# A change to a kernel

A Trainium2 kernel in raw Bass. Each change is traced through the code before it is run; then its result is given, and at the end why.

## The inputs

From the reference program:

~~~python
kernel_name = 'mk_early_fusion_d2_tok_img256_r4_ecc6dc'
~~~

The reference program's inputs, by name, type and shape:

~~~text
x: float32 [8, 1, 1024, 64]
txt: float32 [8, 32, 64]
L0_tok_d_gamma_batched: float32 [1024, 1024]
L0_tok_Wq: float32 [64, 64]
L0_tok_bq: float32 [64]
L0_tok_Wk: float32 [64, 64]
L0_tok_bk: float32 [64]
L0_tok_Wv: float32 [64, 64]
L0_tok_bv: float32 [64]
L0_tok_Wo: float32 [64, 64]
L0_tok_bo: float32 [64]
L0_tok_prelu_a: float32 []
L0_attn_qkv_w: float32 [64, 192]
L0_attn_qkv_b: float32 [192]
L0_attn_proj_w: float32 [64, 64]
L0_attn_proj_b: float32 [64]
L0_attn_rpb_table: float32 [127, 8]
L0_ffn_gate_w: float32 [64, 16]
L0_ffn_gate_b: float32 [16]
L0_ffn_w1: float32 [16, 64, 128]
L0_ffn_b1: float32 [16, 128]
L0_ffn_w2: float32 [16, 128, 64]
L0_ffn_b2: float32 [16, 64]
L0_ffn_gamma: float32 [64]
L0_ffn_beta: float32 [64]
L1_attn_Wq: float32 [64, 64]
L1_attn_Wkv: float32 [128, 64]
L1_attn_Wproj: float32 [64, 64]
L1_attn_bproj: float32 [64]
L1_ffn_ln1_w: float32 [64]
L1_ffn_ln2_w: float32 [64]
L1_ffn_wq: float32 [64, 64]
L1_ffn_wk: float32 [32, 64]
L1_ffn_wv: float32 [32, 64]
L1_ffn_wo: float32 [64, 64]
L1_ffn_router_w: float32 [8, 64]
L1_ffn_w1: float32 [8, 170, 64]
L1_ffn_w2: float32 [8, 64, 170]
L1_ffn_w3: float32 [8, 170, 64]
~~~

## The kernel

This version passes the check below. Parts that the changes do not touch are left out, as marked.

~~~python
from contextlib import ExitStack
import numpy as np
import concourse.bass as bass
from concourse import mybir
F32 = mybir.dt.float32
BF16 = mybir.dt.bfloat16
U32 = mybir.dt.uint32
ALU = mybir.AluOpType
ACT = mybir.ActivationFunctionType
AX = mybir.AxisListType
P = 128
B = 8
# ... lines 13 to 26 left out
        self.nc, self.ctx, self.const, self.stage = nc, ctx, const, stage
# ... lines 28 to 108 left out
def keep_busy(pe, const, bank, n):
    eye = const["eye16"]
    for _ in range(n):
        pe.matmul(bank.rearrange("p (a b) -> p a b", b=P), eye[:, :], eye[:, :].unsqueeze(1).broadcast_to([P, 4, P]),
                  start=True, stop=True)
# ... lines 114 to 136 left out
def arrived(eng, sems, b, par, n=1):
    eng.wait_ge(sems[par], (b // 2 + 1) * 16 * n if isinstance(b, int) else (b - par) * 8 * n + 16 * n)
def token_mix(nc, a, const, ps, h_out):
# ... lines 140 to 144 left out
    with ExitStack() as ctx:
# ... lines 146 to 161 left out
        names = ("w_in", "gt_mm", "gt_cp", "gt_cp_act", "wv_mm", "wv_cp", "xt_mm", "xt_cp", "q_mm", "q_made", "k_mm",
                 "k_made", "v_mm", "v_made", "s_mm", "g_made", "pv_mm", "y_cp", "neg_made", "y_act",
                 "yt_mm", "res_made", "stored", "txt_out")
        S = dict(zip(names, nm.sems(*names)))
# ... lines 166 to 217 left out
        def _(pe):
# ... lines 219 to 226 left out
            def queries(b, par):
                pe.wait_ge(S["xt_cp"], b + 1)
# ... lines 229 to 320 left out
        def _(act):
# ... lines 322 to 324 left out
            def x_turned(b):
                at_least(act, S["v_mm"], b)
                act.wait_ge(S["xt_mm"], b + 1)
                act.activation(xT[:, :], ps[:, SIDE, :], ACT.Identity).then_inc(S["xt_cp"], 1)
# ... lines 329 to 420 left out
def heads_prep(nc, a, const, ps, h_in, qt_d, kt_d, v_d, vt_d):
    H, D = 8, 8
    R = 64
    with ExitStack() as ctx:
# ... lines 425 to 444 left out
        (w_in, w_scaled, zeroed, ones_set, t_in, t_split, consts_set, st_made, agg_made, var_made, tail_set, half_set,
         rstd_made, xn_made, xt_mm, xt_cp, qkv_mm, hi_made, rest_made, qmid_made, kmid_made, low_made, qt_mm, qt_cp, kt_cp,
         tail_cp, vt_made, q_out, k_out, vt_out) = nm.sems(
            "w_in", "w_scaled", "zeroed", "ones_set", "t_in", "t_split", "consts_set", "st_made", "agg_made",
            "var_made", "tail_set", "half_set", "rstd_made", "xn_made", "xt_mm", "xt_cp", "qkv_mm", "hi_made", "rest_made",
            "qmid_made", "kmid_made", "low_made", "qt_mm", "qt_cp", "kt_cp", "tail_cp", "vt_made", "q_out", "k_out", "vt_out")
# ... lines 451 to 494 left out
        def fetch(sp):
            sp.wait_ge(tail_set, 1)
            load(sp, 0, 0)
            sp.dma_start(w[0:C, :], a["L0_attn_qkv_w"]).then_inc(w_in, 16)
            sp.dma_start(w[C:C + 1, :], a["L0_attn_qkv_b"].rearrange("(o c) -> o c", o=1)).then_inc(w_in, 16)
            sp.dma_start(t126[:, :], a["L0_attn_rpb_table"][126:127, :].broadcast_to([P, H])).then_inc(t_in, 16)
            load(sp, 1, 1)
        const["early"][const["building"], "dve"] = {1: lambda dve: measure(dve, 0, 0), 2: lambda dve: norm(dve, 0, 0)}
        yield fetch
        @block.sync
        def _(sp):
            enter(sp, const, "sp")
            first_loads(sp, const)
            for b in range(2):
                sp.wait_ge(cen_made, b + 1)
                load(sp, b + 2, b)
            def store_turned(b, par):
                sp.wait_ge(qt_cp, b * 4 + 4)
                apart(sp, const)
                sp.wait_ge(tail_cp, b * 2 + 2)
                sp.dma_start(qt_d[bass.ds(b, 1)].rearrange("b u p n -> p (b u) n"), qT[:, :, :]).then_inc(q_out, 16)
                sp.wait_ge(kt_cp, b * 4 + 4)
                sp.dma_start(kt_d[bass.ds(b, 1)].rearrange("b u p n -> p (b u) n"), kT[:, par, :, :]).then_inc(k_out, 16)
            for b in range(B):
                par = b % 2
                if b == 4:
                    ahead(sp, const)
                if b > 0:
                    store_turned(b - 1, 1 - par)
                sp.wait_ge(hi_made, (b + 1) * NB)
                sp.wait_ge(vt_made, b + 1)
                sp.dma_start(v_d[bass.ds(b, 1)].rearrange("b p n -> (b p) n"),
                             v[:, par, :, :, :, :].rearrange("p u t s d -> p (u t s d)")).then_inc(v_out[par], 16)
                sp.dma_start(vt_d[bass.ds(b, 1)].rearrange("b p n -> p (b n)"), vt[:, :, :].rearrange("p h d -> p (h d)")).then_inc(vt_out, 16)
                if b + 4 < B:
                    sp.wait_ge(cen_made, b + 3)
                    load(sp, b + 4, par)
            store_turned(B - 1, (B - 1) % 2)
        @block.gpsimd
        def _(pool):
            enter(pool, const, "pool")
            pool.memset(h[:, :, FULL, :], 0.0).then_inc(tail_set, 1)
            pool.memset(half[:, :], -0.5).then_inc(half_set, 1)
            for x in (*qs, *ks):
                pool.memset(x, 0.0).then_inc(stack_zeroed, 1)
            pool.wait_ge(half_set, 1)
            def root(b):
                pool.wait_ge(var_made, b + 1)
                pool.tensor_tensor(rstd[:, :], var[:, :], half[:, :], ALU.pow).then_inc(rstd_made, 1)
                pool.wait_ge(rstd_made, b + 1)
            pool.memset(v[:, :, :, :, :, D:D + 1].rearrange("p b u t s o -> p (b u t s) o"), 1.0).then_inc(ones_set, 1)
            pool.wait_ge(stack_zeroed, 4)
            for i in range(2):
                pool.memset(ks[i].rearrange("p t (h r) -> p t h r", r=R)[:, :, :, 0:3], 1.0).then_inc(ones_set, 1)
                pool.memset(qs[i].rearrange("p t (h r) -> p t h r", r=R)[:, :, :, 3:6], 1.0).then_inc(ones_set, 1)
            root(0)
            pool.wait_ge(ones_set, 7)
            tidy(pool, const)
            root(1)
            for b in range(0, B):
                if b == 0:
                    root(2)
                for m in range(NB):
                    n = tiles(m)
                    pool.wait_ge(rest_made, b * 2 * NB + 2 * m + 1)
                    apart(pool, const)
                    src = rest[:, m, 0, 0:n * C].rearrange("p (a d) -> p a d", d=D)
                    pool.tensor_copy(parts(qs[b % 2], m, 3, 2), src.unsqueeze(2).broadcast_to([P, n * H, 2, D]))\
                        .then_inc(qmid_made, 1)
                pool.wait_ge(qmid_made, (b + 1) * NB)
                if b + 3 < B:
                    root(b + 3)
        @block.tensor
        def _(pe):
            enter(pe, const, "pe")
            pe.wait_ge(zeroed, 2)
            pe.wait_ge(w_in, 32)
            pe.wait_ge(w_scaled, 1)
            pe.wait_ge(consts_set, 6)
            def turn(b):
# ... lines 575 to 580 stand in the diff
                        mm = pe.transpose(ps[0:C, c, (t % 4) * P:(t % 4 + 1) * P], xn[:, t, :], const["eye"][:, :])
# ... lines 582 to 597 stand in the diff
                    if c >= 3:
                        if c % 2:
                            pe.wait_ge(qt_cp, b * 4 + (c - 3) // 2 + 1)
                        else:
                            pe.wait_ge(kt_cp, b * 4 + (c - 3) // 2 + 1)
                    if c < 8:
                        src, u = (ks[par] if c % 2 else qs[par]), c // 2
                        for t in range(FULL):
                            mm = pe.transpose(bank[c % 3][:, t * P:(t + 1) * P], src[:, t, u * P:(u + 1) * P],
                                              const["eye16"][:, :])
                    else:
                        apart(pe, const)
                        for s, src in enumerate((qs[par], ks[par])):
                            for u in range(4):
                                o = (4 * s + u) * TT
                                mm = pe.transpose(bank[c % 3][:, o:o + TT], src[0:TT, FULL, u * P:(u + 1) * P],
                                                  const["eye16"][0:TT, 0:TT])
                    mm.then_inc(qt_mm, 1)
            turn(0)
            heads(0)
            turn(1)
            for b in range(B):
                if b + 1 < B:
                    heads(b + 1)
                if b + 2 < B:
                    turn(b + 2)
                stacks(b, b % 2)
        @block.scalar
        def _(act):
            enter(act, const, "act")
            act.wait_ge(ones_set, 7)
            def copy_turned(b, chunks=range(3)):
                at_least(act, qkv_mm, b * NB)
                for c in chunks:
                    n = min(4, NT - 4 * c) * P
                    act.wait_ge(xt_mm, b * 3 + c + 1)
                    act.activation(xT[0:C, 4 * c * P:4 * c * P + n], ps[0:C, c, 0:n], ACT.Identity).then_inc(xt_cp, 1)
            def high(b, par, m):
                n = tiles(m)
                act.wait_ge(qkv_mm, b * NB + m + 1)
                for j in range(n):
                    for s, (x, slot0, step) in enumerate(((qs[par], 0, 1), (ks[par], 1, 2))):
                        src = ps[:, 3 + m, j * 3 * C + s * C:j * 3 * C + (s + 1) * C].rearrange("p (h d) -> p h d", d=D)
                        dst = parts(x, m, slot0, 3, step)[:, j * H:(j + 1) * H, :, :]
                        act.activation(dst, src.unsqueeze(2).broadcast_to([P, H, 3, D]), ACT.Identity)
                src = ps[:, 3 + m, 0:n * 3 * C].rearrange("p (t c) -> p t c", c=3 * C)[:, :, 2 * C:3 * C]\
                    .rearrange("p t (u s d) -> p t u s d", s=2, d=D)
                for s in range(2):
                    mm = act.activation(v[:, par, :, 2 * m:2 * m + n, s, 0:D].rearrange("p u t d -> p t u d"),
                                        src[:, :, :, s, :], ACT.Identity)
                mm.then_inc(hi_made, 1)
            def copy_keys(b, par, u):
                at_least(act, k_out, (b - 1) * 16)
                act.wait_ge(qt_mm, b * 9 + 2 * u + 2)
                act.activation(kT[:, par, u, 0:TX], ps[:, (2 * u + 1) % 3, :].bitcast(BF16), ACT.Identity).then_inc(kt_cp, 1)
            def step(b, par):
                at_least(act, qt_mm, (b - 1) * 9)
                at_least(act, v_out[par], b // 2 * 16)
                for m in range(NB):
                    high(b, par, m)
                    if b > 0 and m < 4:
                        copy_keys(b - 1, 1 - par, m)
                act.wait_ge(vt_out, b * 16)
                for s in range(2):
                    mm = act.activation(vt[s * TT:(s + 1) * TT, s:H:2, 0:D],
                                        ps[s * TT:(s + 1) * TT, 3 + NB - 1, 2 * C:3 * C]
                                        .rearrange("p (h d) -> p h d", d=D)[:, s:H:2, :], ACT.Identity)
                mm.then_inc(vt_made, 1)
                for m in range(NB):
                    n = tiles(m)
                    act.wait_ge(rest_made, b * 2 * NB + 2 * m + 2)
                    src = rest[:, m, 1, 0:n * C].rearrange("p (a d) -> p a d", d=D)
                    act.activation(parts(ks[par], m, 2, 2, 2), src.unsqueeze(2).broadcast_to([P, n * H, 2, D]), ACT.Identity)\
                        .then_inc(kmid_made, 1)
                if b + 2 < B:
                    copy_turned(b + 2)
            copy_turned(0)
            copy_turned(1)
            for b in range(B):
                step(b, b % 2)
# ... lines 678 to 680 left out
        def _(dve):
# ... lines 682 to 703 left out
            def low(b, m):
                n = tiles(m)
                for s, (x, got, slot, has) in enumerate(((qs[b % 2], 5, 5, 3), (ks[b % 2], 0, 0, 2))):
                    dve.wait_ge((qmid_made, kmid_made)[s], b * NB + m + 1)
                    dve.tensor_tensor(parts(x, m, slot, 1)[:, :, 0, :],
                                      rest[:, m, s, 0:n * C].rearrange("p (a d) -> p a d", d=D),
                                      parts(x, m, has, 1)[:, :, 0, :], ALU.subtract).then_inc(low_made, 1)
            def difference(b, par, m):
# ... lines 712 to 715 left out
                for s, (x, has) in enumerate(((qs[par], 0), (ks[par], 1))):
                    at_least(dve, low_made, (b - 1) * 2 * NB + 2 * m + s + 1)
# ... lines 718 to 758 left out
def attend_causal(nc, a, const, ps, qt_d, kt_d, v_d, vt_d, o_d):
# ... lines 760 to 767 left out
    RING, MRING, QT = 4, 3, 3
# ... lines 769 to 785 left out
    AHEAD, BETWEEN = 9, 3
# ... lines 787 to 1068 left out
def attend_heads(nc, a, const, ps, qt_d, kt_d, v_d, vt_d, o_d, corner):
# ... lines 1070 to 1085 left out
    AHEAD, BETWEEN = 9, 3
# ... lines 1087 to 1405 left out
def project(nc, a, const, ps, stage, heads, D, o_d, w_in_d, bias_d, res_d, h_out, least=None):
# ... lines 1407 to 1410 left out
    with ExitStack() as ctx:
# ... lines 1412 to 1422 left out
        S = dict(zip(("w_in", "b_made", "sum_made", "ot_mm", "den_made", "rden_made", "att_made", "xt_mm", "xt_cp", "y_mm",
                      "hn_made"),
                     nm.sems("w_in", "b_made", "sum_made", "ot_mm", "den_made", "rden_made", "att_made", "xt_mm", "xt_cp",
# ... lines 1426 to 1430 left out
        FRONT, XT, Y = (0, 6), 2, 4
# ... lines 1432 to 1438 left out
            arrived_heads(eng, b)
            at_least(eng, S["sum_made" if NO == 2 else "ot_mm"], b - OB + 1)
            for r0, r1 in parts:
                eng.dma_start(o[r0:r1, b % OB, :, :], o_d[bass.ds(b, 1), :, r0:r1, :].rearrange("b e r n -> r (b e) n"))\
                    .then_inc(o_in[b % OB], 16)
        def sums_in(eng, b):
            eng.wait_ge(o_in[b % OB], 16 * len(parts) * (b // OB + 1))
        def load_rows(sp, b):
            bi = bass.ds(b, 1)
            x = b % RB
            at_least(sp, S["hn_made"], (b - RB + 1) * 2)
            sp.dma_start(res[:, x, 0:FULL, :], res_b[bi, 0:TX, :].rearrange("b (t p) c -> p (b t) c", p=P)).then_inc(res_in[x], 16)
            sp.dma_start(res[0:TT, x, FULL, :], res_b[bi, TX:N, :].rearrange("b n c -> (b n) c")).then_inc(res_in[x], 16)
        def rows_in(eng, b):
            eng.wait_ge(res_in[b % RB], 32 * (b // RB + 1))
        def fetch(sp):
            load(sp, 0)
            for r in (0, C):
                sp.dma_start(w[r:r + C, :], w_in_d).then_inc(S["w_in"], 16)
            if bias_d is not None:
                sp.dma_start(bias[:, :], bias_d.rearrange("(o c) -> o c", o=1).broadcast_to([P, C])).then_inc(S["w_in"], 16)
            load_rows(sp, 0)
            load(sp, 1)
            load_rows(sp, 1)
        def ready(sp, b):
            if b > 0:
                sp.wait_ge(stored[1 - b % 2], 32 * ((b - 1) // 2 + 1))
            sp.wait_ge(stored[b % 2], 32 * (b // 2 + 1))
        const["ready_of"][const["building"]] = ready
        yield fetch
        @block.sync
        def _(sp):
            enter(sp, const, "sp")
            first_loads(sp, const)
            def store(b, par):
                bi = bass.ds(b, 1)
                sp.wait_ge(S["hn_made"], b * 2 + 2)
                sp.dma_start(out_b[bi, 0:TX, :].rearrange("b (t p) c -> p (b t) c", p=P), hn[:, par, 0:FULL, :]).then_inc(stored[par], 16)
                sp.dma_start(out_b[bi, TX:N, :].rearrange("b n c -> (b n) c"), hn[0:TT, par, FULL, :]).then_inc(stored[par], 16)
            load_rows(sp, 2)
            for b in range(B):
                if b + 3 < B:
                    load_rows(sp, b + 3)
                if b == B - 3:
                    ahead(sp, const)
                store(b, b % 2)
        @block.gpsimd
        def _(pool):
            enter(pool, const, "pool")
            def add_parts(b, par):
                sums_in(pool, b)
                at_least(pool, S["ot_mm"], b - 1)
                pool.tensor_tensor(osum[:, par, :], o[:, b % OB, 0, :], o[:, b % OB, 1, :], ALU.add).then_inc(S["sum_made"], 1)
                pool.wait_ge(S["sum_made"], b + 1)
            def add_bias(b):
                x = b % RB
                rows_in(pool, b)
                pool.tensor_tensor(res[:, x, 0:FULL, :], res[:, x, 0:FULL, :], bias[:, :].unsqueeze(1)
                                   .broadcast_to([P, FULL, C]), ALU.add).then_inc(S["b_made"], 1)
                pool.wait_ge(S["b_made"], b * 2 + 1)
                pool.tensor_tensor(res[0:TT, x, FULL, :], res[0:TT, x, FULL, :], bias[0:TT, :], ALU.add)\
                    .then_inc(S["b_made"], 1)
                pool.wait_ge(S["b_made"], b * 2 + 2)
            if NO == 2:
                add_parts(0, 0)
            tidy(pool, const)
            if bias_d is not None:
                pool.wait_ge(S["w_in"], 48)
            for b in range(B):
                if NO == 2 and b + 1 < B:
                    add_parts(b + 1, (b + 1) % 2)
                if bias_d is not None:
                    add_bias(b)
            pool.wait_ge(S["ot_mm"], B)
        @block.tensor
        def _(pe):
            enter(pe, const, "pe")
            def front(b, par):
                if NO == 2:
                    pe.wait_ge(S["sum_made"], b + 1)
# ... lines 1519 to 1525 stand in the diff
                                      const["eye"][0:HR, 0:HR])
# ... lines 1527 to 1533 stand in the diff
                    mm = pe.transpose(ps[:, XT, m * P:(m + 1) * P], att[:, par, 2 * m:2 * m + 2, :].rearrange("p s c -> p (s c)"),
                                      const["eye"][:, :])
                mm.then_inc(S["xt_mm"], 1)
                pe.wait_ge(S["att_made"], b * 3 + 3)
# ... lines 1538 to 1544 stand in the diff
                        mm = pe.matmul(ps[:, Y + s, m * C:(m + 1) * C], xT[s * C:(s + 1) * C, par, m * P:(m + 1) * P],
                                       w[s * C:(s + 1) * C, :], start=True, stop=True)
                pe.wait_ge(S["xt_cp"], b * 2 + 2)
                pe.matmul(ps[0:TT, Y, PAIRS * C:(PAIRS + 1) * C], xT[0:C, par, BANK:BANK + TT], w[0:C, :], start=True, stop=True)\
                    .then_inc(S["y_mm"], 1)
            pe.wait_ge(S["w_in"], 16 * (2 if bias_d is None else 3))
            front(0, 0)
            for b in range(B):
                if b + 1 < B:
                    front(b + 1, (b + 1) % 2)
                turn(b, b % 2)
                if b > 0:
                    back(b - 1, (b - 1) % 2)
            back(B - 1, (B - 1) % 2)
        @block.scalar
        def _(act):
            enter(act, const, "act")
            load(act, 2)
            for b in range(B):
                par = b % 2
                if b + 3 < B:
                    load(act, b + 3)
                at_least(act, S["y_mm"], b - 1)
                act.wait_ge(S["xt_mm"], b * 2 + 1)
                act.activation(xT[:, par, 0:BANK], ps[:, XT, :], ACT.Identity).then_inc(S["xt_cp"], 1)
                act.wait_ge(S["xt_mm"], b * 2 + 2)
                act.activation(xT[0:C, par, BANK:BANK + TT], ps[0:C, XT + 1, 0:TT], ACT.Identity).then_inc(S["xt_cp"], 1)
        @block.vector
        def _(dve):
            enter(dve, const, "dve")
            def front(b, par):
                dve.wait_ge(S["ot_mm"], b + 1)
                at_least(dve, S["xt_mm"], (b - 1) * 2)
                gots = [ps[0:rows(t0), FRONT[par] + t0 // 7, (t0 % 7) * HR:(t0 % 7 + t1 - t0) * HR].rearrange("p (a d) -> p a d", d=DV)
                        for t0, t1 in SPAN]
                srcs = [got[:, :, D] for got in gots]
                if least is not None:
                    for i, (t0, t1) in enumerate(SPAN):
                        safe = den[0:rows(t0), par, t0:t1, :].rearrange("p t h -> p (t h)")
                        dve.tensor_scalar(safe, srcs[i], least, None, ALU.max).then_inc(S["den_made"], 1)
                        srcs[i] = safe
                for i, (t0, t1) in enumerate(SPAN):
                    if least is not None:
                        dve.wait_ge(S["den_made"], b * 3 + i + 1)
                    dve.reciprocal(rden[0:rows(t0), par, t0:t1, :].rearrange("p t h -> p (t h)"), srcs[i]).then_inc(S["rden_made"], 1)
                for i, (t0, t1) in enumerate(SPAN):
                    n = rows(t0)
                    dve.wait_ge(S["rden_made"], b * 3 + i + 1)
                    dve.tensor_tensor(att[0:n, par, t0:t1, :].rearrange("p t (h d) -> p (t h) d", d=D), gots[i][:, :, 0:D],
                                      rden[0:n, par, t0:t1, :].rearrange("p t h -> p (t h)").unsqueeze(2)
                                      .broadcast_to([n, (t1 - t0) * heads, D]), ALU.mult).then_inc(S["att_made"], 1)
            def back(b, par):
                if bias_d is not None:
                    dve.wait_ge(S["b_made"], b * 2 + 2)
                else:
                    rows_in(dve, b)
                if b >= 2:
                    dve.wait_ge(stored[par], 32 * (b // 2))
                dve.wait_ge(S["y_mm"], b + 1)
                dve.tensor_tensor(hn[:, par, 0:FULL, :].rearrange("p (m s) c -> p s m c", s=2),
                                  ps[:, Y:Y + 2, 0:PAIRS * C].rearrange("p s (m c) -> p s m c", c=C),
                                  res[:, b % RB, 0:FULL, :].rearrange("p (m s) c -> p s m c", s=2), ALU.add).then_inc(S["hn_made"], 1)
                dve.tensor_tensor(hn[0:TT, par, FULL, :], ps[0:TT, Y, PAIRS * C:(PAIRS + 1) * C], res[0:TT, b % RB, FULL, :], ALU.add)\
                    .then_inc(S["hn_made"], 1)
            front(0, 0)
            for b in range(B):
                if b + 1 < B:
                    front(b + 1, (b + 1) % 2)
                if b > 0:
                    back(b - 1, (b - 1) % 2)
                if b == B - 4:
                    early(dve, const, "dve", 0)
                if b >= B - 2:
                    early(dve, const, "dve", b - B + 3)
            back(B - 1, (B - 1) % 2)
        yield ready
MT = 6
MN = MT * P
MK = B * N // MN
EN = MN // 2
def relu_units(nc, a, const, ps, stage, h_in, h_out, gate_w, gate_b, w1_d, b1_d, w2_d, b2_d, wg_d):
# ... lines 1626 to 1629 left out
    XN, XT, RING, AHEAD = 4, 3, 8, 5
# ... lines 1631 to 1637 left out
    with ExitStack() as ctx:
# ... lines 1639 to 1656 left out
        x1 = nm.sb("x1", [P, XT, EN])
# ... lines 1658 to 1689 left out
        S = dict(zip(names, nm.sems(*names)))
# ... lines 1691 to 1866 left out
        def _(pe):
# ... lines 1868 to 1877 left out
            def logits(j):
                side_free("logits", j)
                for t in range(MT // 2):
                    mm = pe.matmul(ps[:, SIDE, t * 2 * E:(t + 1) * 2 * E], x1[:, j % XT, t * P:(t + 1) * P],
# ... lines 1882 to 1936 left out
        def _(act):
            enter(act, const, "act")
            def turned(j):
                act.wait_ge(S["side_mm"], use_no["t0", j] + 1)
                if j >= XT:
                    act.wait_ge(S["gx_made"], (j - XT + 1) * PAIRS)
                act.activation(x1[:, j % XT, :], ps[:, SIDE, 0:EN], ACT.Identity).then_inc(S["side_read"], 1)
# ... lines 1944 to 1972 left out
        def _(dve):
# ... lines 1974 to 2016 left out
            def gated(m):
# ... lines 2018 to 2022 left out
                dve.tensor_tensor(gx[:, m % 2, :, :], x1[:, j % XT, :].unsqueeze(1).broadcast_to([P, 2, EN]),
# ... lines 2024 to 2138 left out
        S = dict(zip(names, nm.sems(*names)))
# ... lines 2140 to 2466 left out
def linear_attn(nc, a, const, ps, h_in, o_d):
    H, D = 8, 8
    DV = D + 1
    with ExitStack() as ctx:
# ... lines 2471 to 2491 left out
        names = ("w_in", "zeroed", "ones_set", "st_made", "agg_made", "var_made", "half_set", "rstd_made",
                 "xn_made", "xt_mm", "xt_cp", "kv_mm", "q_mm", "kneg_made", "qneg_made", "kexp_made", "qexp_made",
                 "kf_made", "qf_made", "va_made", "cx_mm", "cb_made", "o_mm", "o_cp")
        S = dict(zip(names, nm.sems(*names)))
# ... lines 2496 to 2571 left out
        def _(pe):
# ... lines 2573 to 2583 left out
            def step(b, par, first, last):
                for t in range(NT):
                    pe.wait_ge(S["xt_cp"], b * 3 + t // 4 + 1)
# ... lines 2587 to 2613 left out
        def _(act):
            enter(act, const, "act")
            def copy_turned(b):
                at_least(act, S["q_mm"], b * 3)
                for c in range(3):
                    n = min(4 * P, N - 4 * c * P)
                    act.wait_ge(S["xt_mm"], b * 3 + c + 1)
                    act.activation(xT[:, 4 * c * P:4 * c * P + n], ps[0:C, 3 + c, 0:n], ACT.Identity)\
                        .then_inc(S["xt_cp"], 1)
# ... lines 2623 to 2678 left out
def causal_prep(nc, a, const, ps, h_in, u_d, qt_d, kt_d, v_d, vt_d):
    HQ, HK, D = 4, 2, 16
    HR = HQ + HK
    with ExitStack() as ctx:
# ... lines 2683 to 2712 left out
        names = ("w_in", "w_scaled", "zeroed", "tail_set", "ones_set", "st_made", "agg_made", "var_made", "root_made",
                 "rstd_made", "cen_made", "u_made", "rsq_made", "msq_made", "var2_made", "root2_made", "rstd2_made", "xn_made",
                 "xt_mm", "xt_cp", "qkv_mm", "st_rope", "tu_rope", "r_made", "v_made", "vt_made", "hi_made", "rest_made",
                 "mid_made", "low_made", "turn_mm", "dve_cp", "act_cp")
        S = dict(zip(names, nm.sems(*names)))
# ... lines 2718 to 2724 left out
        XT, QKV, TURN = 0, 2, 5
# ... lines 2726 to 2767 left out
            made(dve, b, "rstd_made")
            if not (isinstance(b, int) and b < 2):
                dve.wait_ge(u_out[par], (b - par) * 16)
            made(dve, b, "cen_made")
            dve.tensor_tensor(u[:, par, :, :], cen[:, :, :], rstd[:, 0, :].unsqueeze(2).broadcast_to([P, NT, C]), ALU.mult)\
                .then_inc(S["u_made"], 1)
            dve.tensor_tensor(rsq[:, :], rstd[:, 0, :], rstd[:, 0, :], ALU.mult).then_inc(S["rsq_made"], 1)
            made(dve, b, "rsq_made")
            dve.tensor_tensor(msq[:, :], rsq[:, :], stats[:, :, 1], ALU.mult).then_inc(S["msq_made"], 1)
            made(dve, b, "msq_made")
            dve.tensor_scalar(var[:, 1, :], msq[:, :], RMS_EPS, None, ALU.add).then_inc(S["var2_made"], 1)
        def zero_tail(dve):
            dve.memset(h[:, :, FULL, :], 0.0).then_inc(S["tail_set"], 1)
        def fetch(sp):
            sp.wait_ge(S["tail_set"], 1)
            load(sp, 0, 0)
            for dst, src in ((w[:, :], a["L1_ffn_wqkvT"]), (nw[:, :], a["L1_ffn_ln1_w"].rearrange("(c o) -> c o", o=1)),
                             (cos[:, :, :], a["rope_cos"]), (sin[:, :, :], a["rope_sin"])):
                sp.dma_start(dst, src).then_inc(S["w_in"], 16)
            load(sp, 1, 1)
        const["early"][const["building"], "dve"] = {0: zero_tail, 1: lambda dve: measure(dve, 0, 0), 2: lambda dve: norm1(dve, 0, 0)}
        yield fetch
        @block.sync
        def _(sp):
            enter(sp, const, "sp")
            first_loads(sp, const)
            for b in range(2):
                sp.wait_ge(S["cen_made"], b + 1)
                load(sp, b + 2, b)
            def step(b, par):
                bi = bass.ds(b, 1)
                if b == B - 1:
                    ahead(sp, const)
                if b + 4 < B:
                    sp.wait_ge(S["cen_made"], b + 3)
                    load(sp, b + 4, par)
                for e in ("dve", "act"):
                    sp.wait_ge(S[f"{e}_cp"], (b + 1) * len(by_engine[e]))
                sp.dma_start(qt_d[bi].rearrange("b u w p n -> p (b u w) n"), qT[:, par, :, :]).then_inc(qk_out[par], 16)
                sp.dma_start(kt_d[bi].rearrange("b u p n -> p (b u) n"), kT[:, par, :, :]).then_inc(qk_out[par], 16)
            for b in range(B):
                step(b, b % 2)
        @block.gpsimd
        def _(pool):
            enter(pool, const, "pool")
            pool.memset(qs[:, :, :, :], 0.0).then_inc(S["zeroed"], 1)
            pool.memset(ks[:, :, :, :], 0.0).then_inc(S["zeroed"], 1)
            pool.memset(v[:, :, :, :, :], 0.0).then_inc(S["zeroed"], 1)
            pool.wait_ge(S["zeroed"], 4)
            pool.memset(v[:, :, :, :, D:D + 1], 1.0).then_inc(S["ones_set"], 1)
            pool.memset(ks[:, :, :, 6 * D:6 * D + 3], 1.0).then_inc(S["ones_set"], 1)
            tidy(pool, const)
            def store_rows(b, par):
                bi = bass.ds(b, 1)
                pool.wait_ge(S["u_made"], b + 1)
                pool.dma_start(u_b[bi, 0:TX, :].rearrange("b (t p) c -> p (b t) c", p=P), u[:, par, 0:FULL, :]).then_inc(u_out[par], 16)
                pool.dma_start(u_b[bi, TX:N, :].rearrange("b n c -> (b n) c"), u[0:TT, par, FULL, :]).then_inc(u_out[par], 16)
            def step(b, par):
                bi = bass.ds(b, 1)
                if b + 2 < B:
                    store_rows(b + 2, par)
                pool.wait_ge(S["vt_made"], b * 4 + 4)
                pool.wait_ge(S["v_made"], b * 6 + 6)
                for k in range(HK):
                    pool.dma_start(v_d[bi, k].rearrange("b p (t s d) -> (b p) t s d", s=2, d=32), v[:, k, :, :, :])\
                        .then_inc(S["v_out"], 16)
                pool.dma_start(vt_d[bi].rearrange("b p n -> (b p) n"), vt[:, :, :, :].rearrange("p k s d -> p (k s d)"))\
                    .then_inc(S["v_out"], 16)
            for b in range(2):
                store_rows(b, b)
            for b in range(B):
                step(b, b % 2)
        @block.tensor
        def _(pe):
            enter(pe, const, "pe")
            pe.wait_ge(S["w_in"], 64)
            pe.wait_ge(S["w_scaled"], 2)
            def rows_turn(b):
                for t in range(NT):
                    c = t // 4
# ... lines 2848 to 2853 stand in the diff
                        mm.then_inc(S["xt_mm"], 1)
            def heads(b):
                at_least(pe, S["tu_rope"], b * 6)
# ... lines 2857 to 2862 stand in the diff
                    mm = pe.matmul(ps[:, QKV + t // 4, (t % 4) * P:(t % 4 + 1) * P], xT[:, t * P:(t + 1) * P], w[:, :],
                                   start=True, stop=True)
# ... lines 2865 to 2875 stand in the diff
                        for t in range(FULL):
                            mm = pe.transpose(bank[:, t * P:(t + 1) * P], src[:, t, i, :], const["eye16"][:, :])
                    else:
                        for x in range(HR):
                            src, y = (qs, x) if x < HQ else (ks, x - HQ)
                            mm = pe.transpose(bank[:, x * TT:(x + 1) * TT], src[0:TT, FULL, y, :], const["eye16"][0:TT, 0:TT])
                    mm.then_inc(S["turn_mm"], 1)
            rows_turn(0)
            heads(0)
            rows_turn(1)
            for b in range(B):
                if b + 1 < B:
                    heads(b + 1)
                if b + 2 < B:
                    rows_turn(b + 2)
                stacks_turn(b)
        @block.scalar
        def _(act):
            enter(act, const, "act")
            def root(b):
                act.wait_ge(S["var_made"], b + 1)
                act.activation(sq[:, 0, :], var[:, 0, :], ACT.Sqrt).then_inc(S["root_made"], 1)
            def root2(b):
                act.wait_ge(S["var2_made"], b + 1)
                act.activation(sq[:, 1, :], var[:, 1, :], ACT.Sqrt).then_inc(S["root2_made"], 1)
            def values(b, c):
                t0, t1 = TILES[c]
                act.wait_ge(S["st_rope"], b * 3 + c + 1)
                act.wait_ge(S["tu_rope"], b * 6 + 2 * c + 2)
                got = ps[:, QKV + c, 0:(t1 - t0) * P].rearrange("p (t c) -> p t c", c=P)
                for k in range(HK):
                    act.activation(v[:, k, t0:t1, :, 0:D],
                                   got[:, :, 96 + k * D:96 + (k + 1) * D].unsqueeze(2).broadcast_to([P, t1 - t0, 2, D]),
                                   ACT.Identity).then_inc(S["v_made"], 1)
            def rows_turned(b):
                for c in range(3):
                    n = min(4, NT - 4 * c) * P
                    act.wait_ge(S["xt_mm"], b * 3 + c + 1)
                    if c == 0:
                        at_least(act, S["qkv_mm"], b * 3)
                    act.activation(xT[:, 4 * c * P:4 * c * P + n], ps[0:C, XT + c % 2, 0:n], ACT.Identity).then_inc(S["xt_cp"], 1)
            def copy_stacks(b, par, turns):
                for c in turns:
                    kind, i, _ = TURNS[c]
                    n = b * NTURN + c
                    act.wait_ge(S["turn_mm"], n + 1)
                    dst = qT if kind == "q" else kT
                    act.activation(dst[:, par, i, 0:TX], ps[:, TURN + n % 3, :].bitcast(BF16), ACT.Identity)\
                        .then_inc(S["act_cp"], 1)
            def step(b, par, first, last):
                mine = by_engine["act"]
                if not first:
                    if b >= 3:
                        act.wait_ge(qk_out[1 - par], ((b - 1) // 2) * 32)
                    copy_stacks(b - 1, 1 - par, mine[:2])
                at_least(act, S["v_out"], b * 16 * 3)
                values(b, 0)
                if not first:
                    copy_stacks(b - 1, 1 - par, mine[2:3])
                values(b, 1)
                if not first:
                    copy_stacks(b - 1, 1 - par, mine[3:])
                values(b, 2)
                for s in range(2):
                    for k in range(HK):
                        act.activation(vt[s * TT:(s + 1) * TT, k, s, 0:D],
                                       ps[s * TT:(s + 1) * TT, QKV + 2, 96 + k * D:96 + (k + 1) * D], ACT.Identity)\
                            .then_inc(S["vt_made"], 1)
                if first:
                    root(2)
                    root2(2)
                at_least(act, S["turn_mm"], b * NTURN)
                act.wait_ge(S["r_made"], b * 6 + 6)
                act.activation(slots(qs, 0, 3), rq[:, :, :, :].rearrange("p t h d -> p (t h) d").unsqueeze(2)
                               .broadcast_to([P, NT * HQ, 3, D]), ACT.Identity).then_inc(S["hi_made"], 1)
                act.activation(slots(ks, 1, 3, 2), rk[:, :, :, :].rearrange("p t h d -> p (t h) d").unsqueeze(2)
                               .broadcast_to([P, NT * HK, 3, D]), ACT.Identity).then_inc(S["hi_made"], 1)
                if b + 3 < B:
                    root(b + 3)
                for i, (x, y, slot, step, n) in enumerate(((qs, dq, 3, 1, NT * HQ), (ks, dk, 2, 2, NT * HK))):
# ... lines 2956 to 2974 left out
        def _(dve):
# ... lines 2976 to 2995 left out
            def rope(b, c):
# ... lines 2997 to 2999 left out
                got = ps[:, QKV + c, 0:n * P].rearrange("p (t c) -> p t c", c=P)[:, :, 0:HR * D]\
# ... lines 3001 to 3012 left out
            def copy_stacks(b, par, turns):
                for c in turns:
# ... lines 3015 to 3017 left out
                    bank = ps[:, TURN + n % 3, :].bitcast(BF16)
# ... lines 3019 to 3024 left out
            def step(b, par, first, last):
# ... lines 3026 to 3049 left out
                for i, (x, y, has, slot) in enumerate(((qs, dq, 3, 5), (ks, dk, 2, 0))):
                    dve.wait_ge(S["mid_made"], b * 2 + i + 1)
                    dve.tensor_tensor(slots(x, slot, 1)[:, :, 0, :], y[:, :, :], slots(x, has, 1)[:, :, 0, :], ALU.subtract)\
                        .then_inc(S["low_made"], 1)
# ... lines 3054 to 3122 left out
        ps = ctx.enter_context(nc.psum_tensor("ps", [P, 8, BANK], F32))
        const = {
            "eye": ctx.enter_context(nc.sbuf_tensor("eye", [P, P], F32)),
            "eye16": ctx.enter_context(nc.sbuf_tensor("eye16", [P, P], BF16)),
            "ctx": ctx,
            "passed": ctx.enter_context(nc.semaphore("passed")),
            "tidied": ctx.enter_context(nc.semaphore("tidied")),
# ... lines 3130 to 3200 left out
~~~

## The check

Each version is built for the chip and then run in the instruction-level simulator with its race detector on. The run must end, and the outputs must be finite and agree with the reference within bounds. A version can fail by a data race, a semaphore race, a deadlock, NaN or inf, wrong values, a read of memory that it has not written, or a refusal by the build. The simulator fills memory that was never written with NaN and refuses most reads of bytes that still belong to an earlier tile.

## Change 1, to the kernel above

~~~diff
--- before.py
+++ after.py
@@ -575,6 +575,7 @@
                 at_least(pe, tail_cp, (b - 2) * 2)
                 at_least(pe, qt_cp, (b - 2) * 4)
                 at_least(pe, kt_cp, (b - 2) * 4)
+                keep_busy(pe, const, ps[:, 0, :], 3)
                 pe.wait_ge(xn_made, b + 1)
                 for c in range(3):
                     for t in range(4 * c, min(4 * c + 4, NT)):
@@ -582,16 +583,19 @@
                     mm.then_inc(xt_mm, 1)
             def heads(b):
                 for m in range(NB):
-                    pe.wait_ge(xt_cp, b * 3 + m // 2 + 1)
                     at_least(pe, rest_made, (b - 1) * 2 * NB + 2 * m + 2 if b else 0)
                     if m == NB - 1:
                         at_least(pe, vt_made, b)
+                    if m == 0:
+                        keep_busy(pe, const, ps[:, 3, :], 2)
+                    pe.wait_ge(xt_cp, b * 3 + m // 2 + 1)
                     for t in range(2 * m, 2 * m + tiles(m)):
                         mm = pe.matmul(ps[:, 3 + m, (t % 2) * 3 * C:(t % 2 + 1) * 3 * C], xT[:, t * P:(t + 1) * P],
                                        w[:, :], start=True, stop=True)
                     mm.then_inc(qkv_mm, 1)
             def stacks(b, par):
                 at_least(pe, xt_cp, min(b + 3, B) * 3)
+                keep_busy(pe, const, ps[:, 0, :], 4)
                 pe.wait_ge(low_made, (b + 1) * 2 * NB)
                 bank = [ps[:, i, :].bitcast(BF16) for i in range(3)]
                 for c in range(9):
@@ -1519,7 +1523,6 @@
                 else:
                     sums_in(pe, b)
                 at_least(pe, S["att_made"], (b - 1) * 3)
-                keep_busy(pe, const, ps[:, FRONT[par], :], 2)
                 for t in range(NT):
                     src = osum[:, par, t * P:t * P + rows(t)] if NO == 2 else o[:, b % OB, 0, t * P:t * P + rows(t)]
                     mm = pe.transpose(ps[0:rows(t), FRONT[par] + t // 7, (t % 7) * HR:(t % 7 + 1) * HR], src,
@@ -1527,7 +1530,6 @@
                 mm.then_inc(S["ot_mm"], 1)
             def turn(b, par):
                 at_least(pe, S["xt_cp"], b * 2)
-                keep_busy(pe, const, ps[:, XT, :], 2)
                 for m in range(PAIRS):
                     if m in (0, PAIRS - 1):
                         pe.wait_ge(S["att_made"], b * 3 + (1 if m == 0 else 2))
@@ -1538,7 +1540,6 @@
                 pe.transpose(ps[0:C, XT + 1, 0:TT], att[0:TT, par, FULL, :], const["eye"][0:TT, 0:TT]).then_inc(S["xt_mm"], 1)
             def back(b, par):
                 at_least(pe, S["hn_made"], b * 2)
-                keep_busy(pe, const, ps[:, Y, :], 2)
                 pe.wait_ge(S["xt_cp"], b * 2 + 1)
                 for m in range(PAIRS):
                     for s in range(2):
@@ -2848,6 +2849,7 @@
                     if t % 4 == 0:
                         at_least(pe, S["xt_cp"], b * 3 + (1 if c == 2 else 0))
                     if t == 0:
+                        keep_busy(pe, const, ps[:, XT, :], 3)
                         pe.wait_ge(S["xn_made"], b + 1)
                     mm = pe.transpose(ps[0:C, XT + c % 2, (t % 4) * P:(t % 4 + 1) * P], xn[:, t, :], const["eye"][:, :])
                     if t % 4 == 3 or t == NT - 1:
@@ -2857,6 +2859,7 @@
                 at_least(pe, S["st_rope"], b * 3)
                 at_least(pe, S["v_made"], b * 6)
                 at_least(pe, S["vt_made"], b * 4)
+                keep_busy(pe, const, ps[:, QKV, :], 2)
                 for t in range(NT):
                     if t % 4 == 0:
                         pe.wait_ge(S["xt_cp"], b * 3 + t // 4 + 1)
@@ -2865,11 +2868,13 @@
                     if t % 4 == 3 or t == NT - 1:
                         mm.then_inc(S["qkv_mm"], 1)
             def stacks_turn(b):
-                pe.wait_ge(S["low_made"], b * 2 + 2)
                 for c, (kind, i, _) in enumerate(TURNS):
                     n = b * NTURN + c
                     if n >= 3:
                         pe.wait_ge(*copied(n - 3))
+                    if c == 0:
+                        keep_busy(pe, const, ps[:, TURN + n % 3, :], 4)
+                        pe.wait_ge(S["low_made"], b * 2 + 2)
                     bank = ps[:, TURN + n % 3, :].bitcast(BF16)
                     if kind is not None:
                         src = qs if kind == "q" else ks
~~~

### Trace

1. The hunks in order.
- `turn(b)` (heads_prep): three `keep_busy` matmuls into PSUM bank 0, after the `tail_cp`/`qt_cp`/`kt_cp` waits and before `pe.wait_ge(xn_made, b + 1)`.
- `heads(b)`: the `xt_cp` wait moves below the `rest_made` and `vt_made` waits. At m == 0, two `keep_busy` matmuls go into bank 3 before it.
- `stacks(b, par)`: four `keep_busy` matmuls into bank 0, between the `xt_cp` wait and the `low_made` wait.
- `project`: three `keep_busy` calls go (banks FRONT[par], XT = 2, Y = 4). No wait goes with them.
- causal `rows_turn`: three into bank XT = 0 at t == 0, before `xn_made`. `heads`: two into bank QKV = 2. `stacks_turn`: four into bank TURN + n % 3 at c == 0, with the `low_made` wait moved below `copied(n - 3)` and the filler.

2. What does one filler do? `bank.rearrange("p (a b) -> p a b", b=P)` is 4 x 128 = 512 fp32 columns on 128 partitions, one whole 2 KiB bank. The moving operand is `eye16` broadcast to [P, 4, P]. Both operands are bf16 in SBUF and the output is fp32 in one bank, which is legal. `start=True` clears the bank's bits and overwrites its data. Every pending reader of that bank must therefore be finished, whatever columns it reads.

3. `turn(b)`, bank 0. For `turn(1)`, `heads(0)` has just waited `xt_cp` up to 0 + 4//2 + 1 = 3, so all chunks of turn 0 are copied. For `turn(2)`, `heads(1)` waited `xt_cp` 6. Middle trip, b = 3 in the loop, `turn(5)`: it waits `qt_cp` 12, `kt_cp` 12, `tail_cp` 6, which is everything that stacks 0 to 2 wrote. `stacks(2)` waited `xt_cp` 15, so turn 4 is copied as well. The bank is free before the filler. The last call is `turn(7)` at b = 5, with `qt_cp` 20, `kt_cp` 20, `tail_cp` 10 covering stacks 0 to 4. These trips hold.

4. `turn(0)` and the stage boundary. `enter(pe, const, "pe")` is left out. The passing `project` writes bank XT in `turn(0, 0)` where `at_least(pe, S["xt_cp"], 0)` asks for nothing from ACT, which fits an `enter` that orders stages; the printed lines cannot prove more. No fault is shown here.

5. `heads(b)`, bank 3. Its readers for b - 1 are ACT in `high(b - 1, par, 0)` and presumably DVE in `difference`. The filler stands after `rest_made >= (b - 1) * 10 + 2`. The subtraction uses the high parts in `qs`/`ks` that `high` wrote, so it should follow `hi_made`; that wait lies in lines 712 to 715, left out. The old wait on `xt_cp` did not order `high(b - 1)` either, because ACT runs `copy_turned(b)` at the end of `step(b - 2)`. The real matmul into bank 3 thus leaned on the same `rest_made` line that the filler now leans on. Moving one PE wait past others leaves the same set before the real matmul, and adds no cycle.

6. `stacks(b, par)`, bank 0. Users of bank 0 inside one call are c = 0, 3, 6, by `bank[c % 3]`. Who waits for their copies? At odd c: `pe.wait_ge(qt_cp, b * 4 + (c - 3) // 2 + 1)`. At even c >= 4: the same count on `kt_cp`.
- c = 3: qt_cp +1, covers c = 0.
- c = 4: kt_cp +1, covers c = 1.
- c = 5: qt_cp +2, covers c = 2.
- c = 6: kt_cp +2, covers c = 3.
- c = 7: qt_cp +3, covers c = 4.
- c = 8: kt_cp +3, covers c = 5.
The copies of c = 6 (bank 0, qt_cp +4), c = 7 (bank 1, kt_cp +4) and c = 8 (bank 2, tail_cp) are never awaited inside the call.

7. Which line then frees bank 0 from c = 6 before the next call's filler? For b = 1 to 5, `turn(b + 2)` runs between the calls and waits `qt_cp` b * 4. At b = 3 that is 12 = 2 * 4 + 4, the c = 6 copy of `stacks(2)`. Closed for those trips by `at_least(pe, qt_cp, (b - 2) * 4)`.

8. b = 6: `b + 2 < B` is 8 < 8, false, so no turn runs. `heads(7)` runs and waits `rest_made` up to 6 * 10 + 10 = 70. Whether DVE copies the c = 6 stack of batch 5 before its last difference of batch 6 depends on lines 718 to 758, left out. Open, and not needed for the verdict.

9. b = 7: `b + 1 < B` is 8 < 8, false, so neither `heads` nor `turn` runs. PE goes from the tail of `stacks(6)` straight into `stacks(7)`. The waits between the c = 6 transposes of `stacks(6)` and the filler are:
- at c = 7: `qt_cp` 24 + 3 = 27;
- at c = 8: `kt_cp` 27;
- `at_least(pe, xt_cp, min(10, 8) * 3)` = 24, already met when `stacks(6)` asked for the same 24.
The copy of c = 6 raises `qt_cp` to 28, and no PE line asks for 28 before `keep_busy(pe, const, ps[:, 0, :], 4)`.

10. Could something else order it? `apart(pe, const)` at c = 8 has a hidden body, but it gets no batch or count from which to form 28. `kt_cp` 27 is the ACT copy of c = 5, which awaits `qt_mm` 6 * 9 + 6 = 60; c = 6 becomes ready only at 61, so ACT's progress says nothing of that reader. The reader of c = 6 is not ACT, whose `copy_keys` takes odd stacks only; it must be the DVE, which raises `qt_cp`.

11. What guarded this before? The first write to bank 0 in `stacks(7)` stood behind `low_made` 80. `low(7, m)` is DVE work, so it could follow the batch 6 copies in that queue. The filler now passes ahead of that wait. The PE writes 512 columns of identity over bank 0 while the query stack of batch 6 may still be unread or mid-read. The Trainium skill's page on PSUM says that two engines on the same bank and quadrant at once collide and that the hardware does not arbitrate.

12. Remaining places. `project`: only fillers leave; each following transpose or matmul keeps its own wait, and overwrites what it needs.

13. causal `rows_turn`: `xt_cp` b * 3 precedes the bank 0 filler, covering c = 2 of b - 1, the last user of that bank. `heads`: `st_rope`, `tu_rope`, `v_made` and `vt_made` of b - 1 cover bank 2. `stacks_turn`: `copied(n - 3)` is exactly the previous user of bank TURN + n % 3, and it stands above the filler. This one is placed as the heads_prep filler should have been judged: after the copy of its own bank.

14. Weighing. The fault in step 9 needs no hidden line: `stacks(7)` writes bank 0 with no order against the DVE read of c = 6 from `stacks(6)`. Step 8 may expose the same pair one batch sooner. Wrong query values could follow, but the unordered PE write against the DVE read is what the race detector should meet first. The forecast is a data race on PSUM bank 0 in heads_prep.

Verdict before the run: it fails with a data race (chance of passing: 6 in 100).

### Result

The version failed with a data race.

~~~text
PsumBankConflict: PSUM bank conflict (core 0): PE WRITE(ps) and the earlier DVE READ(ps) both use PSUM bank 0, partitions 0-31, and nothing orders them: the earlier instruction is DVE instruction #469 and engine PE is only synchronized with DVE instructions through #466.
Prior Instruction I-3751 : DVE TensorCopy wait:S[pre_qt_mm]>=61 out=[dt.bfloat16@pre_qT_set+3168:[[4224, 128], [1, 1024]]] in=[dt.bfloat16@ps_set:[[8192, 128], [1, 1024]]]  update:S[pre_qt_cp]++1
Current Instruction I-2462 :  PE Matmult wait:S[pre_xt_cp]>=24 out=[dt.float32@ps_set:[[4096, 128], [1, 512]]] in=[dt.bfloat16@eye16_set:[[128, 128], [0, 4], [1, 128]], dt.bfloat16@eye16_set:[[128, 128], [1, 128]]] start_tensor_calc=True stop_tensor_calc=True tile_size=(128, 128) tile_position=(0, 0) 
~~~

## Trying a fix

Step 9 found it. The prior DVE copy waits `pre_qt_mm` >= 61, the seventh turn of batch 6, and raises `qt_cp` to 28. The current PE matmul, with `pre_xt_cp` >= 24, is the filler of `stacks(7)`. The repair can supply `qt_cp` >= b * 4 above it.

~~~diff
--- before.py
+++ after.py
@@ -596,4 +596,5 @@
             def stacks(b, par):
                 at_least(pe, xt_cp, min(b + 3, B) * 3)
+                at_least(pe, qt_cp, b * 4)
                 keep_busy(pe, const, ps[:, 0, :], 4)
                 pe.wait_ge(low_made, (b + 1) * 2 * NB)
~~~

Each batch raises `qt_cp` four times, so b * 4 covers the bank 0 copy at c = 6 of the batch before, in every trip. In the passing kernel that copy likely came before the batch's last `low_made`, so the wait should add no cycle. The risk left is a later fault that this one hid, chiefly a causal filler in its first trip, with its bank's readers in the stage before. Those placements otherwise look guarded, so a pass is likely. Chance of passing: 89 in 100.

The patched version passed the check.

The run confirms that the wait for `qt_cp` >= b * 4 orders the filler; the patched version was not run on a chip. It cures the fault and keeps each filler. For b = 1 to 5 the preceding `turn` already waited for that count, so the count is newly asked for only at b = 6 and 7. At b = 7 it puts the filler after the copy that raced; whether b = 6 needed it rests on left-out DVE lines. The printed code shows no other place to mend. "Likely" marks the guess about `low_made`.

## Why change 1 failed

The deciding rule, from the trace of the race and the Trainium skill's PSUM page, is that two engines must be ordered per bank and quadrant. The page says that the hardware does not arbitrate, so a chip is exposed to a collision error and bad query data (not run). Before the change, `pe.wait_ge(low_made, (b + 1) * 2 * NB)` stood before the call's first write to bank 0; the DVE raises it, likely after the copies.

The trace in hindsight. The forecast was right. Steps 9 and 11 decided it, and both hold.

Step 10 inferred a DVE reader from left-out code, and the message confirms it. It also shows that `apart(pe, const)` does not order this pair. Step 8 stayed open on left-out lines; the run reported no conflict at `stacks(6)`, and the patched version waits there for `qt_cp` 24 in any case. Step 4 (`enter`) and step 5 (`difference` following `hi_made`) rested on left-out lines. Step 11 guessed the DVE order behind `low_made`.

To carry over. When filler matmuls are placed ahead of a wait, count for every loop trip, the last ones included, which remaining wait covers the last reader of that PSUM bank, especially where a helper such as `turn` no longer runs and its waits go with it.
